# A change to a kernel

A Trainium2 kernel in Tile. Each change is traced through the code before it is run; then its result is given, and at the end why.

## The inputs

From the reference program:

~~~python
kernel_name = 'mk_xattn_ffn_d2_seqx_r8_2cb4d1'
~~~

The reference program's inputs, by name, type and shape:

~~~text
x: float32 [128, 64, 128]
ctx_768: float32 [128, 64, 96]
L0_xattn_q_w: float32 [128, 128]
L0_xattn_q_b: float32 [128]
L0_xattn_kv_w: float32 [96, 256]
L0_xattn_kv_b: float32 [256]
L0_xattn_proj_w: float32 [128, 128]
L0_xattn_proj_b: float32 [128]
L0_ffn_w1_w: float32 [512, 128]
L0_ffn_w1_s: float32 [512]
L0_ffn_w2_w: float32 [512, 128]
L0_ffn_w2_s: float32 [512]
L0_ffn_h1_w: float32 [512, 512]
L0_ffn_h1_s: float32 [512]
L0_ffn_h2_w: float32 [512, 512]
L0_ffn_h2_s: float32 [512]
L0_ffn_w3_w: float32 [128, 512]
L0_ffn_w3_s: float32 [128]
L1_xattn_w_q: float32 [128, 1024]
L1_xattn_w_k: float32 [96, 1024]
L1_xattn_w_v: float32 [96, 1024]
L1_xattn_w_out: float32 [1024, 128]
L1_xattn_b_out: float32 [128]
L1_ffn_router_w: float32 [8, 128]
L1_ffn_router_b: float32 [8]
L1_ffn_w1: float32 [8, 128, 512]
L1_ffn_b1: float32 [8, 512]
L1_ffn_w2: float32 [8, 512, 128]
L1_ffn_b2: float32 [8, 128]
L1_ffn_gamma: float32 [128]
L1_ffn_beta: float32 [128]
~~~

## The kernel

This version passes the check below. Lines that stand in the diff are not repeated here, as marked.

~~~python
from contextlib import ExitStack
import concourse.bass as bass
import concourse.tile as tile
from concourse import mybir
from concourse.masks import make_identity
from concourse._compat import with_exitstack
F32 = mybir.dt.float32
F32R = mybir.dt.float32r
BF = mybir.dt.bfloat16
AF = mybir.ActivationFunctionType
ALU = mybir.AluOpType
# ... lines 12 to 30 stand in the diff
            took = next(cur[1])
            if took is None:
                cur[0] = min(s[0] for s in live if s is not cur) + 1e-3
            else:
                cur[0] += took * cur[5]
        except StopIteration:
            cur[2] += 1
# ... lines 38 to 44 stand in the diff
    nc = tc.nc
    x_d, ctx_d = a["x"], a["ctx_768"]
    NT = x_d.shape[0] // 512
    xv = x_d.rearrange("(t c p) d -> t p c d", c=4, p=128)
# ... lines 49 to 177 stand in the diff
        stt = st([128, 4, 6], F32, "bst")
        mv = st([128, 4, 2], F32, "mv")
        for c in range(4):
            nc.vector.bn_stats(stt[:, c, :], src[:, c, :])
            nc.vector.bn_aggr(mv[:, c, :], stt[:, c, :])
        ve = st([128, 4], F32, "ve")
        nc.gpsimd.tensor_scalar(ve, mv[:, :, 1], EPS, None, ALU.add)
        rs = st([128, 4], F32, "rs")
        nc.gpsimd.tensor_tensor(rs, ve, mhalf, ALU.pow)
        for c in range(4):
            nc.vector.tensor_scalar(
                dst[:, c, :], src[:, c, :], mv[:, c, 0:1], rs[:, c : c + 1],
                ALU.subtract, ALU.mult,
            )
    def transposed(src, rows=128):
        t = ps("sm")
        for c in range(4):
            nc.tensor.transpose(t[0:rows, c * 128 : c * 128 + 128], src[:, c, :], ident)
        return t
    def split(t):
        v = st([128, 2, 512], F32R, "xs")
        nc.scalar.copy(v[:, 0, :], t)
        nc.vector.tensor_tensor(v[:, 1, :], t, v[:, 0, :].bitcast(F32), ALU.subtract)
        return v
    def passes(dst, pairs, first=True, last=True):
        pairs = [(w, x) for w, x in pairs if w is not None]
        for n, (w, x) in enumerate(pairs):
            mm(dst, lhsT=w, rhs=x, start=first and n == 0, stop=last and n == len(pairs) - 1)
    def sub(w, *idx):
        return None if w is None else w[idx]
    def three(dst, wh, wl, xh, xl, first=True, last=True):
        passes(dst, ((wh, xh), (wh, xl), (wl, xh)), first, last)
# ... lines 210 to 240 stand in the diff
        yield 1.0
        t = ps("mm")
        mm(t, lhsT=kv0[:, 0:128], rhs=cT, start=True, stop=True)
        kT = st([128, 512], F32, "kT")
        nc.scalar.copy(kT, t)
        yield 0.9
        t = transposed(xn)
        xT = st([128, 512], F32, "xT", 1)
        nc.scalar.copy(xT, t)
        yield 0.5
        t = ps("mm")
        for c in range(4):
            cs = slice(c * 128, c * 128 + 128)
            mm(t[:, cs], lhsT=cT[:, cs], rhs=kv0[:, 128:256], start=True, stop=True)
        for c in range(2):
            rows = slice(64 * c, 64 * c + 64)
            src = t[rows, :].rearrange("p (x d) -> p x d", d=8)
            if c:
                nc.scalar.copy(vbd[rows, :, c, 0:8], src)
            else:
                nc.vector.tensor_copy(vbd[rows, :, c, 0:8], src)
        yield 0.9
        t = ps("mm")
        mm(t, lhsT=qw0, rhs=xT, start=True, stop=True)
        qs = []
        for half in range(2):
            q = st([128, 4, 4, 64], F32, "q")
            tv = t[:, half * 256 : half * 256 + 256].rearrange("p (b q) -> p b q", b=4)
            for j in range(4):
                if j % 2:
                    nc.scalar.activation(q[:, :, j, :], tv, AF.Identity,
                                         bias=qbias[:, j : j + 1], scale=qscale[:, j : j + 1])
                else:
# ... lines 274 to 281 stand in the diff
                t = ps("sm")
                for b4 in range(4):
                    b = half * 4 + b4
                    for jp in range(2):
                        lhsT = top_half(qs[half][rows, b4, 2 * jp : 2 * jp + 2, :]
                                        .rearrange("p j q -> p (j q)"))
                        rhs = top_half(kT[rows, keys(b)])
# ... lines 289 to 303 stand in the diff
                rows = slice(32 * g, 32 * g + 32)
                t = ps("st")
                for u in range(2):
                    for c in range(2):
                        b = r * 4 + c * 2 + u
                        mm(t[64 * c : 64 * c + 64, u * 256 : u * 256 + 256],
# ... lines 310 to 327 stand in the diff
                g, j = h // 4, h % 4
                for u in range(2):
                    mm(o_t[64 * u : 64 * u + 64, :, h, :],
                       lhsT=pt[g][:, u * 256 + j * 64 : u * 256 + j * 64 + 64],
                       rhs=vbd[:, (r * 2 + u) * 16 + h, :, :], start=True, stop=True)
                if h == 7:
                    yield 0.5
            o_f = o[:, 0:288].rearrange("p (x d) -> p x d", d=9)
            rec = st([128, 32], F32, "rec")
            nc.vector.reciprocal(rec, o_f[:, :, 8])
            on = st([128, 2, 128], F32, "on")
            nc.vector.tensor_tensor(
# ... lines 340 to 346 stand in the diff
            oT = st([128, 2, 128], F32, "oT", 1)
            nc.scalar.copy(oT.rearrange("p c q -> p (c q)"), t[:, 0:256])
            yield 0.6
            t = ps("mm")
            for c in range(2):
                mm(t[:, c * 128 : c * 128 + 128], lhsT=oT[:, c, :], rhs=pj0, start=True, stop=True)
            Xc = X[:, r * 2 : r * 2 + 2, :].rearrange("p c d -> p (c d)")
            nc.vector.tensor_tensor(Xc, t[:, 0:256], Xc, ALU.add)
            yield 0.5
        done.add(("A0", i))
# ... lines 357 to 483 stand in the diff
                nc.scalar.activation(mT, t[0:16, 0:128], AF.Copy, scale=-1.0)
                nc.sync.dma_start(
                    out=y[96:97].rearrange("p b h q -> p (b h q)")
# ... lines 487 to 582 stand in the diff
        xn = st([128, 4, 128], F32, "xn")
        layer_norm(xn, tg)
# ... lines 585 to 612 stand in the diff
    from concourse.bass_utils import run_bass_kernel_spmd
    nc = bacc.Bacc("TRN2", target_bir_lowering=False, num_devices=1)
    arrays, args = {}, {}
    for name, v in layouts(inputs).items():
        arrays[f"in_{name}_dram"] = v
        args[name] = nc.dram_tensor(
            f"in_{name}_dram", v.shape, mybir.dt.from_np(v.dtype), kind="ExternalInput"
        ).ap()
    out = nc.dram_tensor("out_0_dram", args["x"].shape, F32, kind="ExternalOutput").ap()
    with tile.TileContext(nc) as tc:
        body(tc, args, out)
    r = run_bass_kernel_spmd(nc, [arrays], core_ids=[0])
    return r.results[0]["out_0_dram"].reshape(128, 64, 128)
~~~

## The check

Each version is built for the chip and then run in the instruction-level simulator with its race detector on. The run must end, and the outputs must be finite and agree with the reference within bounds. A version can fail by a data race, a semaphore race, a deadlock, NaN or inf, wrong values, a read of memory that it has not written, or a refusal by the build. The simulator fills memory that was never written with NaN and refuses most reads of bytes that still belong to an earlier tile. Tile gives a tile its slot at its first write; tiles of one tag take their slots in the order in which the code first writes them, while other ready work may be reordered; a deadlock over slots is found when the kernel is built.

## Change 1, to the kernel above

~~~diff
--- before.py
+++ after.py
@@ -12,19 +12,25 @@
 AX = mybir.AxisListType
 PSUM = bass.MemoryType.PSUM
 EPS = 1e-5
-TERN = True
-B = dict(X=5, xn=2, xs=3, cT=3, q=3, kT=1, pt=5, h=8, hf=3, y=2, va=2, oT1=2, on1=1, C=1)
-TT = 92.0
-OFF = dict(P=-20.0, A0=0.0, F0=110.0, A1a=220.0, A1b=240.0, F1=330.0)
-STR = dict(P=1.0, A0=3.0, F0=3.0, A1a=3.0, A1b=2.5, F1=2.0)
+AHEAD = 1
+LAG = {'ln': 1.0, 'sp': 0.63, 'q': 0.6, 'm0': 0.5, 'sh': 0.6, 'pv0': 0.39, 'on0': 0.45, 'oc0': 0.5, 'f0a': 0, 'f0h': 0.5, 'f0o': 0.5, 'm1': 0.3, 'pv1': 1.31, 'on1': 0.78, 'o1': 0.5, 'cs': 0.5, 'f1': 1.08}
+B = {'X': 4, 'xn': 2, 'xs': 2, 'cT': 3, 'q': 2, 'kT': 1, 'pt': 5, 'h': 6, 'hf': 3, 'y': 2, 'oT1': 2, 'on1': 1, 'C': 1}
+BG = dict(B, X=2, cT=1, pt=4, hf=2, xs=1, xn=1, y=1)
+PB = {'mm': 3, 'st': 2, 'sm': 3}
+TT = 95.0
+OFF = {'P': -11.5, 'A0': 0.0, 'F0': 93.2, 'A1a': 179.7, 'A1b': 216.5, 'F1': 316.9}
+STR = {'P': 1.0, 'A0': 3.0, 'F0': 3.07, 'A1a': 3.91, 'A1b': 2.48, 'F1': 4.7}
+TTG = 420.0
+OFFG = {'P': -20.0, 'A0': 0.0, 'F0': 90.0, 'A1a': 200.0, 'A1b': 215.0, 'F1': 360.0}
 def top_half(ap):
     v = ap.bitcast(BF)
     n = v.shape[-1]
     return v[..., 1:n:2]
-def merge(streams, n):
+def merge(streams, n, per):
     live = []
-    for fn, off, stretch in streams:
-        live.append([off, fn(0), 0, fn, off, stretch])
+    for fn, off, stretch, first in streams:
+        if first < n:
+            live.append([first * per + off, fn(first), first, fn, off, stretch])
     while live:
         cur = min(live, key=lambda s: s[0])
         try:
@@ -38,7 +44,7 @@
             if cur[2] == n:
                 live.remove(cur)
             else:
-                cur[0] = max(cur[0], cur[2] * TT + cur[4])
+                cur[0] = max(cur[0], cur[2] * per + cur[4])
                 cur[1] = cur[3](cur[2])
 @with_exitstack
 def body(ctx: ExitStack, tc: tile.TileContext, a: dict, out: bass.AP):
@@ -49,129 +55,148 @@
     cv = ctx_d.rearrange("(t c p) d -> t p c d", c=4, p=128)
     ov = out.rearrange("(t c p) d -> t p c d", c=4, p=128)
     wp = ctx.enter_context(tc.tile_pool(name="w", bufs=1))
-    psp = ctx.enter_context(tc.tile_pool(name="ps", bufs=1, space=PSUM))
-    PB = dict(mm=3, st=2, sm=3)
+    mm = nc.tensor.matmul
+    ALL = slice(None)
+    env = {}
+    state, unit, done = {}, {}, set()
     def ps(tag):
-        return psp.tile([128, 512], F32, tag=tag, bufs=PB[tag], name=tag)
-    mm = nc.tensor.matmul
+        return env["ps"].tile([128, 512], F32, tag=tag, bufs=PB[tag], name=tag)
+    def st(shape, dt, tag, bufs=2):
+        if tag in env["keep"]:
+            env["kept"] = env.get("kept", 0) + 1
+            return wp.tile(shape, dt, name=f"{tag}k{env['kept']}")
+        return env["sb"].tile(shape, dt, tag=tag, bufs=env["bufs"].get(tag, bufs), name=tag)
+    def after(what):
+        while what not in done and what[1] >= 0:
+            yield None
+    def rows(v):
+        return v.rearrange("(k p) o -> p k o", p=128)
+    def load(name, src, shape, eng=nc.sync, pool=wp):
+        t = pool.tile(shape, F32, name=name)
+        eng.dma_start(out=t, in_=src)
+        return t
+    def P(i):
+        yield from after(("F1", i - env["bufs"]["X"]))
+        yield from after(("C", i - env["bufs"]["C"]))
+        X = st([128, 4, 128], F32, "X")
+        nc.sync.dma_start(out=X, in_=xv[i])
+        C = st([128, 4, 96], F32, "C")
+        nc.sync.dma_start(out=C, in_=cv[i])
+        state[i] = dict(X=X, C=C)
+        done.add(("P", i))
+        yield 1
     setup = ExitStack()
-    stp = setup.enter_context(tc.tile_pool(name="stage", bufs=2))
+    stp = setup.enter_context(tc.tile_pool(name="stage", bufs=1))
+    env.update(keep=("X", "cT"), bufs=B,
+               sb=setup.enter_context(tc.tile_pool(name="sb0", bufs=1)),
+               ps=setup.enter_context(tc.tile_pool(name="ps0", bufs=1, space=PSUM)))
+    ahead = min(AHEAD, NT)
+    for _ in P(0):
+        pass
+    kv0 = wp.tile([97, 256], F32, name="kv0")
+    nc.scalar.dma_start(out=kv0[0:96, :], in_=a["L0_xattn_kv_w"])
+    nc.scalar.dma_start(out=kv0[96:97, :], in_=a["L0_xattn_kv_b"].unsqueeze(0))
+    qw0 = load("qw0", a["L0_xattn_q_w"], [128, 128], nc.scalar)
+    cols = load("cols", a["cols"], [128, 23])
+    w1s, w2s, h1s, h2s, fb1 = (cols[:, 4 * n : 4 * n + 4] for n in range(5))
+    qb, w3s, bo = cols[:, 20:21], cols[:, 21:22], cols[:, 22:23]
+    bias = load("bias", a["rows"].partition_broadcast(128), [128, 4, 128], nc.scalar)
+    pb0, fb2, gam, bet = (bias[:, n, :] for n in range(4))
+    tern = (("h1", rows(a["h1T"]), 4, 512), ("h2", rows(a["h2T"]), 4, 512),
+            ("w1", rows(a["w1T"]), 1, 512), ("w2", rows(a["w2T"]), 1, 512),
+            ("w3", rows(a["w3T"]), 4, 128))
+    staged = {}
+    for n, (name, src, k, m) in enumerate(tern):
+        staged[name] = load("s" + name, src, [128, k, m], (nc.sync, nc.scalar)[n % 2], stp)
+    wqk = stp.tile([128, 8, 224], F32, name="wqk")
+    nc.sync.dma_start(out=wqk[:, :, 0:128], in_=rows(a["wqT"]))
+    nc.scalar.dma_start(out=wqk[:, :, 128:224], in_=rows(a["wkT"]))
+    pj0 = load("pj0", a["L0_xattn_proj_w"], [128, 128])
+    swv = load("swv", a["L1_xattn_w_v"], [96, 1024], nc.sync, stp)
+    swo = load("swo", rows(a["L1_xattn_w_out"]), [128, 8, 128], nc.scalar, stp)
+    sf1 = load("sf1", a["L1_ffn_w1"][0], [128, 512], nc.sync, stp)
+    f2 = load("f2", rows(a["L1_ffn_w2"][0]), [128, 4, 128], nc.scalar)
     ident = wp.tile([128, 128], F32, name="ident")
     make_identity(nc, ident)
     identb = wp.tile([128, 128], BF, name="identb")
-    nc.vector.tensor_copy(identb, ident)
+    nc.gpsimd.tensor_copy(identb, ident)
+    ones = wp.tile([128, 1], F32, name="ones")
+    nc.gpsimd.memset(ones, 1.0)
     mhalf = wp.tile([128, 4], F32, name="mhalf")
     nc.gpsimd.memset(mhalf, -0.5)
-    def load(name, src, shape):
-        t = wp.tile(shape, F32, name=name)
-        nc.sync.dma_start(out=t, in_=src)
-        return t
-    def bcast(name, key):
-        n = a[key].shape[0]
-        t = wp.tile([128, n], F32, name=name)
-        nc.sync.dma_start(out=t, in_=a[key].partition_broadcast(128))
-        return t
-    def column(name, key, n=4):
-        t = wp.tile([128, n], F32, name=name)
-        nc.sync.dma_start(out=t, in_=a[key].rearrange("(c p) -> p c", p=128))
-        return t
     qscale = wp.tile([128, 4], F32, name="qscale")
     nc.vector.tensor_reduce(
         qscale, ident.rearrange("p (g j d) -> p j g d", g=4, j=4), AX.XY, ALU.add
     )
     nc.vector.tensor_scalar(qscale, qscale, 8.0 ** -0.5, None, ALU.mult)
-    qb = column("qb", "L0_xattn_q_b", 1)
     qbias = wp.tile([128, 4], F32, name="qbias")
     nc.vector.tensor_scalar(qbias, qscale, qb, None, ALU.mult)
-    qw0 = load("qw0", a["L0_xattn_q_w"], [128, 128])
-    kv0 = wp.tile([97, 256], F32, name="kv0")
-    nc.sync.dma_start(out=kv0[0:96, :], in_=a["L0_xattn_kv_w"])
-    nc.sync.dma_start(out=kv0[96:97, :], in_=a["L0_xattn_kv_b"].unsqueeze(0))
-    pj0 = load("pj0", a["L0_xattn_proj_w"], [128, 128])
-    pb0 = bcast("pb0", "L0_xattn_proj_b")
-    def split_weight(name, src, shape, low=True):
-        n = 1
-        for s in shape[1:]:
-            n *= s
-        hi = wp.tile(shape, F32R, name=name + "h")
-        lo = wp.tile(shape, F32R, name=name + "l") if low else None
-        stage = stp.tile([128, 2048], F32, tag="stage", name="stage")
-        v = stage[0 : shape[0], 0:n]
-        if len(shape) == 3:
-            v = v.rearrange("p (a b) -> p a b", b=shape[2])
-        nc.sync.dma_start(out=v, in_=src)
-        nc.scalar.copy(hi, v)
-        if low:
-            nc.vector.tensor_tensor(lo, v, hi.bitcast(F32), ALU.subtract)
-        return hi, lo
-    w1h, w1l = split_weight("w1", a["w1T"], [128, 512], not TERN)
-    w2h, w2l = split_weight("w2", a["w2T"], [128, 512], not TERN)
-    h1h, h1l = split_weight("h1", a["h1T"].rearrange("(k p) o -> p k o", p=128), [128, 4, 512], not TERN)
-    h2h, h2l = split_weight("h2", a["h2T"].rearrange("(k p) o -> p k o", p=128), [128, 4, 512], not TERN)
-    w1s = column("w1s", "L0_ffn_w1_s")
-    w2s = column("w2s", "L0_ffn_w2_s")
-    h1s = column("h1s", "L0_ffn_h1_s")
-    h2s = column("h2s", "L0_ffn_h2_s")
-    w3 = load("w3", a["w3T"].rearrange("(k p) o -> p k o", p=128), [128, 4, 128])
-    w3s = bcast("w3s", "L0_ffn_w3_s")
-    wq1 = stp.tile([128, 2048], F32, tag="stage", name="stage")
-    nc.sync.dma_start(
-        out=wq1[:, 0:1024].rearrange("p (k c) -> p k c", k=8),
-        in_=a["wqT"].rearrange("(k p) c -> p k c", p=128),
-    )
-    nc.sync.dma_start(
-        out=wq1[:, 1024:1792].rearrange("p (k c) -> p k c", k=8),
-        in_=a["wkT"].rearrange("(k p) c -> p k c", p=128),
-    )
-    ah = wp.tile([128, 16, 96], F32R, name="ah")
-    al = wp.tile([128, 16, 96], F32R, name="al")
-    for par in range(2):
-        for half in range(2):
-            t = ps("mm")
-            tv = t[:, 0:384].rearrange("p (h e) -> p h e", h=4)
-            for i in range(4):
-                k = half * 4 + i
-                r = slice(64 * par, 64 * par + 64)
-                mm(
-                    tv[:, i, :],
-                    lhsT=wq1[r, k * 128 : k * 128 + 128],
-                    rhs=wq1[r, 1024 + k * 96 : 1024 + k * 96 + 96],
-                    start=True,
-                    stop=True,
-                )
-            tmp = stp.tile([128, 384], F32, tag="a", name="tmp")
-            nc.scalar.activation(tmp, t[:, 0:384], AF.Copy, scale=0.125)
-            tm = tmp.rearrange("p (h e) -> p h e", h=4)
-            hs = slice(half * 8 + par, half * 8 + 8, 2)
-            nc.scalar.copy(ah[:, hs, :], tm)
-            nc.vector.tensor_tensor(al[:, hs, :], tm, ah[:, hs, :].bitcast(F32), ALU.subtract)
-    wvh, wvl = split_weight("wv", a["L1_xattn_w_v"], [96, 1024])
-    wo = load("wo", a["L1_xattn_w_out"].rearrange("(k p) o -> p k o", p=128), [128, 8, 128])
-    bo = bcast("bo", "L1_xattn_b_out")
-    f1h, f1l = split_weight("f1", a["L1_ffn_w1"][0], [128, 512])
-    fb1 = wp.tile([128, 4], F32, name="fb1")
-    nc.sync.dma_start(out=fb1, in_=a["L1_ffn_b1"][0].rearrange("(c p) -> p c", p=128))
-    f2 = load("f2", a["L1_ffn_w2"][0].rearrange("(k p) o -> p k o", p=128), [128, 4, 128])
-    fb2 = wp.tile([128, 128], F32, name="fb2")
-    nc.sync.dma_start(out=fb2, in_=a["L1_ffn_b2"][0].partition_broadcast(128))
-    gam = bcast("gam", "L1_ffn_gamma")
-    bet = bcast("bet", "L1_ffn_beta")
-    vbds = []
-    for i in range(1):
-        v = wp.tile([128, 64, 2, 9], F32, name=f"vbd{i}")
-        nc.gpsimd.memset(v, 0.0)
-        for r in range(2):
-            nc.gpsimd.memset(v[64 * r : 64 * r + 64, :, r, 8:9], 1.0)
-        vbds.append(v)
+    vbd = wp.tile([128, 64, 2, 9], F32, name="vbd")
+    nc.gpsimd.memset(vbd, 0.0)
+    for r in range(2):
+        nc.gpsimd.memset(vbd[64 * r : 64 * r + 64, :, r, 8:9], 1.0)
     m0s = []
     for i in range(2):
-        v = wp.tile([128, 128], BF, name=f"m0{i}")
+        v = wp.tile([128, 256], BF, name=f"m0{i}")
         nc.gpsimd.memset(v, 0.0)
         m0s.append(v)
-    setup.close()
-    sb = ctx.enter_context(tc.tile_pool(name="sb", bufs=1))
-    def st(shape, dt, tag, bufs=2):
-        return sb.tile(shape, dt, tag=tag, bufs=B.get(tag, bufs), name=tag)
+    va = wp.tile([128, 2, 8, 130], F32, name="va")
+    nc.gpsimd.memset(va, 0.0)
+    for r in range(2):
+        nc.gpsimd.memset(va[64 * r : 64 * r + 64, :, :, 65 * r + 64 : 65 * r + 65], 1.0)
+    high = {}
+    off = wp.tile([128, 8], F32, name="off")
+    flag = wp.tile([1, 1], F32, name="flag")
+    flagi = wp.tile([1, 1], mybir.dt.int32, name="flagi")
+    ah = wp.tile([128, 12, 128], F32R, name="ah")
+    al = wp.tile([128, 12, 128], F32R, name="al")
+    split_weights = {}
+    def hi_lo(name, src, shape):
+        hi = wp.tile(shape, F32R, name=name + "h")
+        lo = wp.tile(shape, F32R, name=name + "l")
+        nc.scalar.copy(hi, src)
+        nc.vector.tensor_tensor(lo, src, hi.bitcast(F32), ALU.subtract)
+        split_weights[name] = hi, lo
+    def weights(_):
+        for n, (name, _, k, m) in enumerate(tern):
+            t = staged[name]
+            hi = wp.tile([128, k, m], F32R, name=name + "h")
+            nc.scalar.copy(hi, t)
+            tf, hf = (v.rearrange("p k m -> p (k m)") for v in (t, hi.bitcast(F32)))
+            diff = stp.tile([128, 2048], F32, tag="diff", name="diff")
+            nc.vector.scalar_tensor_tensor(diff[:, 0 : k * m], tf, 1.0, hf, ALU.mult,
+                                           ALU.not_equal, accum_out=off[:, n : n + 1])
+            high[name] = hi
+            yield 2
+        t = ps("sm")
+        mm(t[0:1, 0:5], lhsT=ones, rhs=off[:, 0:5], start=True, stop=True)
+        nc.vector.tensor_reduce(flag, t[0:1, 0:5], AX.X, ALU.add)
+        nc.vector.tensor_scalar(flagi, flag, 1.0, None, ALU.min)
+        yield 1
+        for g in range(4):
+            tmp = stp.tile([128, 384], F32, tag="tmp", bufs=2, name="tmp")
+            for e in range(2):
+                t = ps("mm")
+                tv = t[:, 0:192].rearrange("p (h e) -> p h e", h=2)
+                r = slice(64 * e, 64 * e + 64)
+                for h in range(2):
+                    k = g * 2 + h
+                    mm(tv[:, h, :], lhsT=wqk[r, k, 0:128], rhs=wqk[r, k, 128:224],
+                       start=True, stop=True)
+                nc.scalar.activation(tmp.rearrange("p (h e c) -> p e h c", h=2, e=2)[:, e], tv,
+                                     AF.Copy, scale=0.125)
+            for src, cs in ((tmp[:, 0:288], slice(0, 96)), (tmp[:, 288:384], slice(96, 128))):
+                src = src.rearrange("p (k e) -> p k e", k=3)
+                hi, lo = ah[:, 3 * g : 3 * g + 3, cs], al[:, 3 * g : 3 * g + 3, cs]
+                nc.scalar.copy(hi, src)
+                nc.vector.tensor_tensor(lo, src, hi.bitcast(F32), ALU.subtract)
+            yield 2
+        hi_lo("wv", swv, [96, 1024])
+        yield 1
+        hi_lo("wo", swo, [128, 8, 128])
+        yield 1
+        hi_lo("f1", sf1, [128, 512])
+        yield 1
     def bc(t):
         return t.unsqueeze(1).broadcast_to([128, 4, 128])
     def layer_norm(dst, src):
@@ -210,31 +235,18 @@
     def keys(b):
         n = (b // 4 * 4 + b % 2 * 2 + b % 4 // 2) * 64
         return slice(n, n + 64)
-    ALL = slice(None)
-    state = {}
-    unit = {}
-    done = set()
-    def after(what):
-        while what not in done:
-            yield None
-    def P(i):
-        X = st([128, 4, 128], F32, "X")
-        nc.sync.dma_start(out=X, in_=xv[i])
-        C = st([128, 4, 96], F32, "C")
-        nc.sync.dma_start(out=C, in_=cv[i])
-        state[i] = dict(X=X, C=C)
-        done.add(("P", i))
-        yield 1
     def A0(i):
         yield from after(("P", i))
+        yield from after(("A1b", i - env["bufs"]["cT"]))
         s = state[i]
         X, C = s["X"], s["C"]
-        vbd, m0T = vbds[i % len(vbds)], m0s[i % 2]
+        m0T = m0s[i % 2]
         t = transposed(C, 96)
         cT = st([97, 512], F32, "cT")
         s["cT"] = cT
         nc.gpsimd.memset(cT[96:97, :], 1.0)
         nc.scalar.copy(cT[0:96, :], t[0:96, :])
+        done.add(("C", i))
         xn = st([128, 4, 128], F32, "xn")
         layer_norm(xn, X)
         nc.gpsimd.tensor_tensor(X, X, bc(pb0), ALU.add)
@@ -274,8 +286,8 @@
                     nc.vector.tensor_scalar(q[:, :, j, :], tv, qb, qscale[:, j : j + 1],
                                             ALU.add, ALU.mult)
             qs.append(q)
-        yield 1.5
-        m0 = st([128, 4, 16], F32, "m0")
+        yield 0.9 + LAG["q"]
+        m0 = st([128, 2, 4, 8], F32, "m0")
         for half in range(2):
             for g in range(4):
                 rows = slice(32 * g, 32 * g + 32)
@@ -289,15 +301,17 @@
                         u = (b4 * 2 + jp) * 64
                         mm(t[:, u : u + 64], lhsT=lhsT, rhs=rhs, start=True, stop=True)
                 nc.vector.tensor_reduce(
-                    m0[:, g, half * 8 : half * 8 + 8],
-                    t.rearrange("p (u k) -> p u k", k=64), AX.X, ALU.max,
+                    m0[:, :, g, half * 4 : half * 4 + 4].rearrange("p j b -> p b j"),
+                    t.rearrange("p (b j k) -> p b j k", j=2, k=64), AX.X, ALU.max,
                 )
                 yield 0.25
-        yield 0.5
+        yield LAG["m0"]
         t = ps("sm")
-        nc.tensor.transpose(t[0:64, 0:128], m0.rearrange("p g u -> p (g u)"), ident)
-        nc.scalar.activation(m0T[0:64, :], t[0:64, 0:128], AF.Copy, scale=-1.0)
-        yield 0.5
+        for jp in range(2):
+            nc.tensor.transpose(t[0:32, jp * 128 : jp * 128 + 128],
+                                m0[:, jp].rearrange("p g b -> p (g b)"), ident)
+        nc.scalar.activation(m0T[0:32, :], t[0:32, 0:256], AF.Copy, scale=-1.0)
+        yield LAG["sh"]
         for r in range(2):
             pt = []
             for g in range(4):
@@ -310,18 +324,16 @@
                            lhsT=kT[rows, keys(b)],
                            rhs=qs[r][rows, c * 2 + u, :, :].rearrange("p j q -> p (j q)"),
                            start=True, stop=False)
-                    for jp in range(2):
-                        for c in range(2):
-                            x = g * 16 + (r * 4 + c * 2 + u) * 2 + jp
-                            n = u * 256 + jp * 128
-                            mm(t[64 * c : 64 * c + 64, n : n + 128],
-                               lhsT=identb[:, x : x + 1].broadcast_to([128, 64]), rhs=m0T,
-                               start=False, stop=(jp == 1))
+                    for c in range(2):
+                        x = g * 8 + r * 4 + c * 2 + u
+                        mm(t[64 * c : 64 * c + 64, u * 256 : u * 256 + 256],
+                           lhsT=identb[:, x : x + 1].broadcast_to([128, 64]), rhs=m0T,
+                           start=False, stop=True)
                 p = st([128, 512], F32, "pt")
                 nc.scalar.activation(p, t, AF.Exp)
                 pt.append(p)
                 yield 1.2
-            yield 0.4
+            yield LAG["pv0"]
             o = ps("sm")
             o_t = o[:, 0:288].rearrange("p (c h d) -> p c h d", c=2, h=16)
             for h in range(16):
@@ -340,7 +352,7 @@
                 on.rearrange("p c (h d) -> p (c h) d", d=8), o_f[:, :, 0:8],
                 rec.unsqueeze(2).broadcast_to([128, 32, 8]), ALU.mult,
             )
-            yield 1.0
+            yield 0.5 + LAG["on0"]
             t = ps("sm")
             for c in range(2):
                 nc.tensor.transpose(t[:, c * 128 : c * 128 + 128], on[:, c, :], ident)
@@ -357,127 +369,123 @@
     def F0(i):
         yield from after(("A0", i))
         X = state[i]["X"]
+        (w1h, w1l), (w2h, w2l), (h1h, h1l), (h2h, h2l), (w3h, w3l) = (
+            env["w"][k] for k in ("w1", "w2", "h1", "h2", "w3"))
         xn = st([128, 4, 128], F32, "xn")
         layer_norm(xn, X)
-        yield 1.0
+        yield LAG["ln"]
         xs = split(transposed(xn))
         xh, xl = xs[:, 0, :], xs[:, 1, :]
-        yield 0.8
-        h = []
-        for f in range(4):
-            fs = slice(f * 128, f * 128 + 128)
-            t1 = ps("mm")
-            three(t1, w1h[:, fs], sub(w1l, ALL, fs), xh, xl)
-            sl = st([128, 512], F32, "hf")
-            nc.scalar.activation(sl, t1, AF.Silu, scale=w1s[:, f : f + 1])
-            t2 = ps("mm")
-            three(t2, w2h[:, fs], sub(w2l, ALL, fs), xh, xl)
-            hf = st([128, 512], F32, "hf")
-            nc.vector.scalar_tensor_tensor(hf, t2, w2s[:, f : f + 1], sl, ALU.mult, ALU.mult)
-            hk = st([128, 2, 512], F32R, "h")
-            nc.scalar.copy(hk[:, 0, :], hf)
-            nc.gpsimd.tensor_tensor(hk[:, 1, :], hf, hk[:, 0, :].bitcast(F32), ALU.subtract)
-            h.append(hk)
+        yield LAG["sp"]
+        def hidden(hf):
+            hk = st([128, 2, 2, 256], F32R, "h")
+            nc.scalar.copy(hk[:, 0], hf)
+            nc.gpsimd.tensor_tensor(hk[:, 1], hf, hk[:, 0].bitcast(F32), ALU.subtract)
+            return hk
+        hs = []
+        for half in range(2):
+            toks = slice(half * 256, half * 256 + 256)
+            h = []
+            for fp in range(2):
+                t1, t2 = ps("mm"), ps("mm")
+                sl, hf = (st([128, 2, 256], F32, "hf") for _ in range(2))
+                for e in range(2):
+                    f = fp * 2 + e
+                    fs, es = slice(f * 128, f * 128 + 128), slice(e * 256, e * 256 + 256)
+                    three(t1[:, es], w1h[:, 0, fs], sub(w1l, ALL, 0, fs), xh[:, toks], xl[:, toks])
+                    nc.scalar.activation(sl[:, e, :], t1[:, es], AF.Silu, scale=w1s[:, f : f + 1])
+                for e in range(2):
+                    f = fp * 2 + e
+                    fs, es = slice(f * 128, f * 128 + 128), slice(e * 256, e * 256 + 256)
+                    three(t2[:, es], w2h[:, 0, fs], sub(w2l, ALL, 0, fs), xh[:, toks], xl[:, toks])
+                    nc.vector.scalar_tensor_tensor(hf[:, e, :], t2[:, es], w2s[:, f : f + 1],
+                                                   sl[:, e, :], ALU.mult, ALU.mult)
+                h.append(hidden(hf))
+                yield 0.9
+            hs.append(h)
+        yield LAG["f0a"]
+        for wh, wl, sc in ((h1h, h1l, h1s), (h2h, h2l, h2s)):
+            for half in range(2):
+                h, h2 = hs[half], []
+                for fp in range(2):
+                    t = ps("mm")
+                    hf = st([128, 2, 256], F32, "hf")
+                    for e in range(2):
+                        f = fp * 2 + e
+                        fs, es = slice(f * 128, f * 128 + 128), slice(e * 256, e * 256 + 256)
+                        for k in range(4):
+                            three(t[:, es], wh[:, k, fs], sub(wl, ALL, k, fs),
+                                  h[k // 2][:, 0, k % 2, :], h[k // 2][:, 1, k % 2, :],
+                                  k == 0, k == 3)
+                            if k % 2:
+                                yield 0.45
+                        nc.scalar.activation(hf[:, e, :], t[:, es], AF.Gelu,
+                                             scale=sc[:, f : f + 1])
+                    h2.append(hidden(hf))
+                hs[half] = h2
+                yield LAG["f0h"]
+        t = ps("mm")
+        hf = st([128, 2, 256], F32, "hf")
+        for half in range(2):
+            h, es = hs[half], slice(half * 256, half * 256 + 256)
+            for k in range(4):
+                three(t[:, es], w3h[:, k, :], sub(w3l, ALL, k), h[k // 2][:, 0, k % 2, :],
+                      h[k // 2][:, 1, k % 2, :], k == 0, k == 3)
+            nc.scalar.activation(hf[:, half, :], t[:, es], AF.Copy, scale=w3s)
             yield 0.9
+        yield LAG["f0o"]
+        t = ps("sm")
+        for c in range(4):
+            nc.tensor.transpose(t[:, c * 128 : c * 128 + 128],
+                                hf[:, c // 2, c % 2 * 128 : c % 2 * 128 + 128], ident)
+        Xf = X.rearrange("p c d -> p (c d)")
+        nc.vector.tensor_tensor(Xf, t, Xf, ALU.add)
+        done.add(("F0", i))
         yield 0.5
-        for wh, wl, sc, last in ((h1h, h1l, h1s, False), (h2h, h2l, h2s, True)):
-            h2 = []
-            for f in range(4):
-                fs = slice(f * 128, f * 128 + 128)
-                t = ps("mm")
-                for k in range(4):
-                    three(t, wh[:, k, fs], sub(wl, ALL, k, fs), h[k][:, 0, :], h[k][:, 1, :],
-                          k == 0, k == 3)
-                    yield 0.45
-                if last:
-                    if f % 2 == 0:
-                        h2.append(st([128, 2, 512], F32, "h"))
-                    nc.scalar.activation(h2[-1][:, f % 2, :], t, AF.Gelu, scale=sc[:, f : f + 1])
-                else:
-                    hf = st([128, 512], F32, "hf")
-                    nc.scalar.activation(hf, t, AF.Gelu, scale=sc[:, f : f + 1])
-                    hk = st([128, 2, 512], F32R, "h")
-                    nc.scalar.copy(hk[:, 0, :], hf)
-                    nc.gpsimd.tensor_tensor(hk[:, 1, :], hf, hk[:, 0, :].bitcast(F32),
-                                            ALU.subtract)
-                    h2.append(hk)
-            h = h2
-            yield 0.5
-        t = ps("mm")
-        for c in range(4):
-            for k in range(4):
-                mm(t[:, c * 128 : c * 128 + 128],
-                   lhsT=h[k // 2][:, k % 2, c * 128 : c * 128 + 128],
-                   rhs=w3[:, k, :], start=(k == 0), stop=(k == 3))
-            yield 0.9
-        tmp = st([128, 4, 128], F32, "hf")
-        nc.vector.tensor_tensor(tmp, t.rearrange("p (c d) -> p c d", c=4), bc(w3s), ALU.mult)
-        nc.gpsimd.tensor_tensor(X, X, tmp, ALU.add)
-        done.add(("F0", i))
-        yield 0.1
     def A1a(i):
         yield from after(("F0", i))
         s = state[i]
         X, cT = s["X"], s["cT"]
-        cS = st([96, 2, 512], F32R, "cS", 1)
-        for r in range(2):
-            cs = slice(r * 256, r * 256 + 256)
-            cN = cT[0:96, cs].rearrange("p (u c k) -> p c u k", u=2, c=2)
-            hi = cS[:, 0, cs].rearrange("p (c u k) -> p c u k", u=2, c=2)
-            lo = cS[:, 1, cs].rearrange("p (c u k) -> p c u k", u=2, c=2)
-            nc.scalar.copy(hi, cN)
-            nc.gpsimd.tensor_tensor(lo, cN, hi.bitcast(F32), ALU.subtract)
         xn = st([128, 4, 128], F32, "xn")
         layer_norm(xn, X)
-        yield 1.0
+        yield LAG["ln"]
         xs = split(transposed(xn))
-        nc.gpsimd.tensor_tensor(X, X, bc(bo), ALU.add)
-        yield 0.8
+        yield LAG["sp"]
         for half in range(2):
             toks = slice(half * 256, half * 256 + 256)
             for hg in range(2):
+                n = i * 4 + half * 2 + hg
+                yield from after(("scores", n - env["bufs"]["y"]))
                 y = st([97, 4, 8, 64], F32, "y")
-                for hp in range(4):
+                for w in range(3):
                     t = ps("mm")
                     for e in range(2):
-                        h = hg * 8 + 2 * hp + e
-                        three(t[0:96, e * 256 : e * 256 + 256], ah[:, h, :], al[:, h, :],
+                        k = hg * 6 + 2 * w + e
+                        three(t[:, e * 256 : e * 256 + 256], ah[:, k, :], al[:, k, :],
                               xs[:, 0, toks], xs[:, 1, toks])
+                    h0, h1 = ((0, 1), (2, 4), (5, 6))[w]
+                    nc.scalar.copy(
+                        y[0:96, :, h0 : h1 + 1 : h1 - h0, :].rearrange("p b h q -> p h b q"),
+                        t[0:96, :].rearrange("p (h b q) -> p h b q", h=2, b=4))
                     for e in range(2):
-                        src = t[0:96, e * 256 : e * 256 + 256].rearrange("p (b q) -> p b q", b=4)
-                        if e:
-                            nc.scalar.copy(y[0:96, :, 2 * hp + e, :], src)
-                        else:
-                            nc.vector.tensor_copy(y[0:96, :, 2 * hp + e, :], src)
-                    yield 0.7
-                va = st([128, 2, 8, 65], F32, "va")
-                nc.gpsimd.memset(va[:, :, :, 64:65], 1.0)
-                for c in range(2):
-                    tk = slice(half * 256 + c * 128, half * 256 + c * 128 + 128)
-                    t = ps("mm")
-                    ns = slice(hg * 512, hg * 512 + 512)
-                    passes(t, ((cS[:, 0, tk], wvh[:, ns]), (cS[:, 0, tk], wvl[:, ns]),
-                               (cS[:, 1, tk], wvh[:, ns])))
-                    src = t.rearrange("p (h d) -> p h d", h=8)
-                    if c:
-                        nc.scalar.copy(va[:, c, :, 0:64], src)
-                    else:
-                        nc.vector.tensor_copy(va[:, c, :, 0:64], src)
+                        k = (2 * w + e) % 3
+                        nc.vector.tensor_copy(
+                            y[32 * k : 32 * k + 32, :, 3 + (2 * w + e) // 3 * 4, :],
+                            t[96:128, e * 256 : e * 256 + 256].rearrange("p (b q) -> p b q", b=4))
                     yield 0.65
                 m1 = st([128, 16], F32, "m1")
                 for b2 in range(2):
                     t = ps("sm")
                     for u in range(8):
                         b4, hp = b2 * 2 + u // 4, u % 4
-                        b = half * 4 + b4
                         lhsT = top_half(y[0:96, b4, 2 * hp : 2 * hp + 2, :]
                                         .rearrange("p h q -> p (h q)"))
-                        rhs = top_half(cT[0:96, keys(b)])
+                        rhs = top_half(cT[0:96, keys(half * 4 + b4)])
                         mm(t[:, u * 64 : u * 64 + 64], lhsT=lhsT, rhs=rhs, start=True, stop=True)
                     nc.vector.tensor_reduce(m1[:, b2 * 8 : b2 * 8 + 8],
                                             t.rearrange("p (u k) -> p u k", k=64), AX.X, ALU.max)
                     yield 0.25
-                yield 0.3
+                yield LAG["m1"]
                 t = ps("sm")
                 nc.tensor.transpose(t[0:16, 0:128], m1, ident)
                 mT = st([16, 128], F32, "mT")
@@ -487,96 +495,132 @@
                     .rearrange("p (r x) -> p r x", x=128),
                     in_=mT,
                 )
-                unit[i, half, hg] = y, va
-                done.add(("A1a", i, half, hg))
+                unit[n] = y
+                done.add(("A1a", n))
                 yield 0.1
     def A1b(i):
-        yield from after(("A1a", i, 0, 0))
+        yield from after(("A1a", i * 4))
         s = state[i]
         X, cT = s["X"], s["cT"]
+        woh, wol = split_weights["wo"]
+        wvh, wvl = split_weights["wv"]
+        cS = st([96, 2, 512], F32R, "cS", 1)
+        nc.scalar.copy(cS[:, 0, :], cT[0:96, :])
+        nc.gpsimd.tensor_tensor(cS[:, 1, :], cT[0:96, :], cS[:, 0, :].bitcast(F32), ALU.subtract)
+        yield LAG["cs"]
         for half in range(2):
-            oTs = [st([128, 8, 128], F32, "oT1") for _ in range(2)]
+            oTs = []
             for hg in range(2):
-                yield from after(("A1a", i, half, hg))
-                y, va = unit.pop((i, half, hg))
+                n = i * 4 + half * 2 + hg
+                yield from after(("A1a", n))
+                y = unit.pop(n)
+                for u in range(2):
+                    tk = slice(half * 256 + u * 128, half * 256 + u * 128 + 128)
+                    t = ps("mm")
+                    ns = slice(hg * 512, hg * 512 + 512)
+                    passes(t, ((cS[:, 0, tk], wvh[:, ns]), (cS[:, 0, tk], wvl[:, ns]),
+                               (cS[:, 1, tk], wvh[:, ns])))
+                    for c in range(2):
+                        rows = slice(64 * c, 64 * c + 64)
+                        dst = va[rows, u, :, 65 * c : 65 * c + 64]
+                        src = t[rows, :].rearrange("p (h d) -> p h d", h=8)
+                        if c:
+                            nc.scalar.copy(dst, src)
+                        else:
+                            nc.vector.tensor_copy(dst, src)
+                    yield 0.65
                 pts = []
-                for c in range(2):
+                for u in range(2):
                     t = ps("st")
-                    for r in range(2):
-                        b4 = 2 * c + r
-                        b = half * 4 + b4
-                        mm(t[64 * r : 64 * r + 64, :], lhsT=cT[:, keys(b)],
+                    for c in range(2):
+                        b4 = 2 * c + u
+                        mm(t[64 * c : 64 * c + 64, :], lhsT=cT[:, keys(half * 4 + b4)],
                            rhs=y[:, b4, :, :].rearrange("p h q -> p (h q)"),
                            start=True, stop=True)
                     pt = st([128, 512], F32, "pt")
                     nc.scalar.activation(pt, t, AF.Exp)
                     pts.append(pt)
                     yield 0.9
+                done.add(("scores", n))
+                yield LAG["pv1"]
+                on = st([128, 2, 8, 64], F32, "on1")
+                for h0, h1 in ((0, 3), (3, 6), (6, 8)):
+                    o = ps("sm")
+                    w = h1 - h0
+                    o_t = o[:, 0 : w * 130].rearrange("p (h x) -> p h x", x=130)
+                    for h in range(h0, h1):
+                        for u in range(2):
+                            mm(o_t[64 * u : 64 * u + 64, h - h0, :],
+                               lhsT=pts[u][:, h * 64 : h * 64 + 64], rhs=va[:, u, h, :],
+                               start=True, stop=True)
+                    o_c = o[:, 0 : w * 130].rearrange("p (h c d) -> p h c d", c=2, d=65)
+                    rec = st([128, 3, 2], F32, "rec1")
+                    nc.vector.reciprocal(rec[:, 0:w], o_c[:, :, :, 64])
+                    nc.vector.tensor_tensor(
+                        on[:, :, h0:h1, :].rearrange("p c h d -> p h c d"), o_c[:, :, :, 0:64],
+                        rec[:, 0:w].unsqueeze(3).broadcast_to([128, w, 2, 64]), ALU.mult)
+                    yield 0.27 * w
+                yield LAG["on1"]
+                oT = st([128, 2, 4, 256], F32R, "oT1")
                 for c in range(2):
-                    pt = pts[c]
-                    on = st([128, 8, 64], F32, "on1")
-                    for h0 in (0, 4):
-                        o = ps("sm")
-                        o_t = o[:, 0:260].rearrange("p (h d) -> p h d", d=65)
-                        for h in range(4):
-                            for r in range(2):
-                                rows = slice(64 * r, 64 * r + 64)
-                                mm(o_t[rows, h, :],
-                                   lhsT=pt[rows, (h0 + h) * 64 : (h0 + h) * 64 + 64],
-                                   rhs=va[rows, c, h0 + h, :], start=True, stop=True)
-                        rec = st([128, 4], F32, "rec1")
-                        nc.vector.reciprocal(rec, o_t[:, :, 64])
-                        nc.vector.tensor_tensor(
-                            on[:, h0 : h0 + 4, :], o_t[:, :, 0:64],
-                            rec.unsqueeze(2).broadcast_to([128, 4, 64]), ALU.mult)
-                        yield 0.6
-                    yield 0.5
-                    onf = on.rearrange("p (k h) d -> p k (h d)", h=2)
+                    onf = on[:, c].rearrange("p (k h) d -> p k (h d)", h=2)
                     t = ps("sm")
                     for k in range(4):
                         nc.tensor.transpose(t[:, k * 128 : k * 128 + 128], onf[:, k, :], ident)
-                    dst = oTs[c][:, hg * 4 : hg * 4 + 4, :].rearrange("p k t -> p (k t)")
-                    if c:
-                        nc.scalar.copy(dst, t)
-                    else:
-                        nc.vector.tensor_copy(dst, t)
+                    src = t.rearrange("p (k q) -> p k q", k=4)
+                    hi, lo = (oT[:, e, :, c * 128 : c * 128 + 128] for e in range(2))
+                    nc.scalar.copy(hi, src)
+                    nc.vector.tensor_tensor(lo, src, hi.bitcast(F32), ALU.subtract)
                     yield 0.45
+                oTs.append(oT)
+            t = ps("mm")
+            for k in range(8):
+                oT = oTs[k // 4]
+                three(t[:, 0:256], woh[:, k, :], wol[:, k, :], oT[:, 0, k % 4, :],
+                      oT[:, 1, k % 4, :], k == 0, k == 7)
+                if k % 2:
+                    yield 0.65
+            ot = st([128, 2, 256], F32, "hf")[:, 0, :]
+            nc.scalar.activation(ot, t[:, 0:256], AF.Identity, bias=bo)
+            yield LAG["o1"]
+            t = ps("sm")
             for c in range(2):
-                t = ps("mm")
-                for k in range(8):
-                    mm(t[:, 0:128], lhsT=oTs[c][:, k, :], rhs=wo[:, k, :],
-                       start=(k == 0), stop=(k == 7))
-                    if k == 3:
-                        yield 0.9
-                Xc = X[:, half * 2 + c, :]
-                nc.vector.tensor_tensor(Xc, t[:, 0:128], Xc, ALU.add)
-                yield 0.9
+                nc.tensor.transpose(t[:, c * 128 : c * 128 + 128], ot[:, c * 128 : c * 128 + 128],
+                                    ident)
+            Xc = X[:, half * 2 : half * 2 + 2, :].rearrange("p c d -> p (c d)")
+            nc.vector.tensor_tensor(Xc, t[:, 0:256], Xc, ALU.add)
+            yield 0.25
         done.add(("A1b", i))
     def F1(i):
         yield from after(("A1b", i))
         X = state[i]["X"]
+        f1h, f1l = split_weights["f1"]
         tg = st([128, 4, 128], F32, "tg", 1)
         layer_norm(tg, X)
-        yield 1.0
+        yield LAG["ln"]
         xs = split(transposed(tg))
         nc.gpsimd.tensor_tensor(tg, tg, bc(fb2), ALU.add)
         nc.gpsimd.tensor_tensor(X, X, bc(bet), ALU.add)
-        yield 0.8
-        h = []
-        for f in range(4):
-            fs = slice(f * 128, f * 128 + 128)
-            t = ps("mm")
-            three(t, f1h[:, fs], f1l[:, fs], xs[:, 0, :], xs[:, 1, :])
-            if f % 2 == 0:
-                h.append(st([128, 2, 512], F32, "h"))
-            nc.scalar.activation(h[-1][:, f % 2, :], t, AF.Relu, bias=fb1[:, f : f + 1])
-            yield 0.65
-        yield 0.3
+        yield LAG["sp"]
+        hs = []
+        for half in range(2):
+            toks = slice(half * 256, half * 256 + 256)
+            h = st([128, 4, 256], F32, "h")
+            for fp in range(2):
+                t = ps("mm")
+                for e in range(2):
+                    f = fp * 2 + e
+                    fs, es = slice(f * 128, f * 128 + 128), slice(e * 256, e * 256 + 256)
+                    three(t[:, es], f1h[:, fs], f1l[:, fs], xs[:, 0, toks], xs[:, 1, toks])
+                    nc.scalar.activation(h[:, f, :], t[:, es], AF.Relu, bias=fb1[:, f : f + 1])
+                yield 0.65
+            hs.append(h)
+        yield LAG["f1"]
         t = ps("mm")
         for c in range(4):
             for k in range(4):
                 mm(t[:, c * 128 : c * 128 + 128],
-                   lhsT=h[k // 2][:, k % 2, c * 128 : c * 128 + 128],
+                   lhsT=hs[c // 2][:, k, c % 2 * 128 : c % 2 * 128 + 128],
                    rhs=f2[:, k, :], start=(k == 0), stop=(k == 3))
             yield 0.9
         nc.vector.tensor_tensor(tg, t.rearrange("p (c d) -> p c d", c=4), tg, ALU.add)
@@ -585,28 +629,59 @@
         nc.gpsimd.tensor_tensor(xn, xn, bc(gam), ALU.mult)
         nc.gpsimd.tensor_tensor(xn, xn, X, ALU.add)
         nc.sync.dma_start(out=ov[i], in_=xn)
-        del state[i]
+        done.add(("F1", i))
         yield 0.1
-    fns = dict(P=P, A0=A0, F0=F0, A1a=A1a, A1b=A1b, F1=F1)
-    merge([(fns[k], OFF[k], STR[k]) for k in fns], NT)
+    for i in range(1, ahead):
+        for _ in P(i):
+            pass
+    merge([(A0, 0.0, 1.0, 0), (weights, 3.0, 1.0, ahead - 1)], ahead, 3.0)
+    general = nc.values_load(flagi, min_val=0, max_val=1,
+                             skip_runtime_bounds_check_because="a minimum with 1 of a count")
+    setup.close()
+    begun = dict(state), set(done)
+    def layers(low, bufs, per, offs):
+        state.clear()
+        done.clear()
+        state.update({k: dict(v) for k, v in begun[0].items()})
+        done.update(begun[1])
+        pools = ExitStack()
+        env.update(ps=pools.enter_context(tc.tile_pool(name=f"ps{low}", bufs=1, space=PSUM)),
+                   w={k: (v, None) for k, v in high.items()}, keep=(), bufs=bufs)
+        if low:
+            lwp = pools.enter_context(tc.tile_pool(name="low", bufs=1))
+            with tc.tile_pool(name="lowstage", bufs=2) as lsp:
+                for name, src, k, m in tern:
+                    t = lsp.tile([128, k, m], F32, tag="t", name="t")
+                    nc.sync.dma_start(out=t, in_=src)
+                    lo = lwp.tile([128, k, m], F32R, name=name + "l")
+                    nc.vector.tensor_tensor(lo, t, high[name].bitcast(F32), ALU.subtract)
+                    env["w"][name] = high[name], lo
+        env["sb"] = pools.enter_context(tc.tile_pool(name=f"sb{low}", bufs=1))
+        merge([(fn, offs[k], STR[k], first) for k, fn, first in (
+            ("P", P, ahead), ("A0", A0, ahead), ("F0", F0, 0), ("A1a", A1a, 0), ("A1b", A1b, 0),
+            ("F1", F1, 0))], NT, per)
+        pools.close()
+    with tc.If(general == 0) as cmp:
+        layers(False, B, TT, OFF)
+    with cmp.Else():
+        layers(True, BG, TTG, OFFG)
 def layouts(inputs):
     import numpy as np
     d = {k: np.asarray(v) for k, v in inputs.items()}
     p = {k: d[k] for k in (
-        "L0_xattn_q_w", "L0_xattn_q_b", "L0_xattn_kv_w", "L0_xattn_kv_b", "L0_xattn_proj_w",
-        "L0_xattn_proj_b",
-        "L0_ffn_w1_s", "L0_ffn_w2_s", "L0_ffn_h1_s", "L0_ffn_h2_s", "L0_ffn_w3_s",
-        "L1_xattn_w_v", "L1_xattn_w_out", "L1_xattn_b_out", "L1_ffn_w1", "L1_ffn_b1",
-        "L1_ffn_w2", "L1_ffn_b2", "L1_ffn_gamma", "L1_ffn_beta")}
+        "L0_xattn_q_w", "L0_xattn_kv_w", "L0_xattn_kv_b", "L0_xattn_proj_w", "L1_xattn_w_v",
+        "L1_xattn_w_out", "L1_ffn_w1", "L1_ffn_w2")}
     p["x"] = d["x"].reshape(-1, 128)
     p["ctx_768"] = d["ctx_768"].reshape(-1, 2, 2, 64 * 96).transpose(0, 2, 1, 3).reshape(-1, 96)
-    p["w1T"] = d["L0_ffn_w1_w"].T
-    p["w2T"] = d["L0_ffn_w2_w"].T
-    p["h1T"] = d["L0_ffn_h1_w"].T
-    p["h2T"] = d["L0_ffn_h2_w"].T
-    p["w3T"] = d["L0_ffn_w3_w"].T
+    for k in ("w1", "w2", "h1", "h2", "w3"):
+        p[k + "T"] = d[f"L0_ffn_{k}_w"].T
     p["wqT"] = d["L1_xattn_w_q"].T
     p["wkT"] = d["L1_xattn_w_k"].T
+    p["cols"] = np.concatenate([v.reshape(-1, 128) for v in (
+        d["L0_ffn_w1_s"], d["L0_ffn_w2_s"], d["L0_ffn_h1_s"], d["L0_ffn_h2_s"], d["L1_ffn_b1"][0],
+        d["L0_xattn_q_b"], d["L0_ffn_w3_s"], d["L1_xattn_b_out"])]).T
+    p["rows"] = np.stack([d["L0_xattn_proj_b"], d["L1_ffn_b2"][0], d["L1_ffn_gamma"],
+                          d["L1_ffn_beta"]])
     return {k: np.ascontiguousarray(v) for k, v in p.items()}
 def kernel(**inputs):
     import concourse.bacc as bacc
~~~

### Trace

1. Hunks in order.
- Constants: new `B`, `BG`, `PB` (mm 3, st 2, sm 3 banks), offsets. `merge` gains `first`, `per`.
- Setup: pools `stage` (bufs 1), `sb0`, `ps0`. `P(0)` and `A0(0)` run before a new `tc.If`. `X` and `cT` of tile 0 are kept in `wp`. New `cols`, `bias`, `va`, `off`, `flag`, `flagi`. `ah`/`al` become [128,12,128].
- `A0`: `m0` [128,2,4,8], `m0T` [128,256], one shift matmul per `c`.
- `F0`: token halves of 256, two groups per `mm` bank, `w3` as `lhsT`, transpose back.
- `A1a`: packed heads, copies out of partitions 96:128.
- `A1b`: `cS` and `va` filled here, block-diagonal PV, split `oT1`, `ot` under tag `hf`.
- `F1`: halves. Tail: `values_load`, `If`/`Else`, each tracing `layers`. `layouts`: `cols`, `rows`.

2. Shapes of `cols`: 4+4+4+4+4+1+1+1 = 23 rows of 128, transposed, so columns 20, 21, 22 are `qb`, `w3s`, `bo`. With `w3h` and `woh` as `lhsT`, output features lie on partitions, so `scale=w3s` and `bias=bo` are correct per-partition operands. `A1b` assigns `rows` locally and never calls the helper of that name.

3. SBUF in setup, KiB per partition. `wp`: X 2, cT 2, kv0 1, qw0 0.5, bias 2, pj0 0.5, f2 2, ident pair 0.75, vbd 4.5, m0s 1, va 8.1, ah/al 12, highs 8+8+2+2+2 = 22, wv 8, wo 8, f1 4, about 79. `stage`: 22+7+4+4+2+diff 8+tmp 3 = 50. `sb0`: C 1.5, xn 4, kT 2, xT 2, q 8, pt 10, on 2, oT 1, small 1, about 32. Total 161, under about 208.

4. SBUF, `If` branch: X 8, C 1.5, xn 4, xs 8, cT 6, q 8, kT 2, xT 2, pt 10, h 6×4 = 24, hf 6, y 16, oT1 16, on1 4, cS 4, tg 2, on 2, oT 1, mT 1, small about 1.5: about 127. With 79 that is about 206, near the limit. In bytes: `wp` 2048+2048+1024+512+92+2048+512+2048+512+256+4+16+16+16+4608+1024+8320+32+4+4+12288+22528+8192+8192+4096 = 80440. `sb`: 8192+1536+4096+8192+6144+8192+2048+2048+10240+24576+6144+16384+16384+4096+4096+2048+2048+1024+1024 = 128512, plus bst 192, mv 64, ve/rs 64, m0 512, rec 256, m1 128, rec1 48 = 129776. Sum 210216. The Trainium skill, SBUF — State Buffer, gives about 208 KiB usable, about 212,800 bytes. That leaves about 2.5 KiB for padding of some 20 small tiles. It fits narrowly. `Else`: lows 22528, and `BG` saves X 4096, cT 4096, pt 2048, hf 2048, xs 4096, xn 2048, y 8192 = 26624, so that branch is smaller.

5. Can tag `h` (6 slots) deadlock in `F0`? Stage one writes 4 tiles (2 per half). Layer h1, half 0 writes 2 more, reading only half 0's pair, whose last matmuls precede the second write; the pair is then released. Half 1 writes 2 into those slots. The peak is 5 if nothing else holds `h`. `F1` holds 2 `h` tiles until its `f2` matmuls. Timing, `If`: `F0` sums about 1+0.63+3.6+4×(3.6+0.5)+1.8+1 = 24.4, ×3.07 = 75, spanning 93 to 168 plus 95i, phase 93 to 73 modulo 95. `F1` starts at 316.9, phase 32; its `h` writes begin after 1.63×4.7 = 7.7 (phase 40) and are read until about phase 40+12+5+17 = 74. These overlap `F0`'s h1/h2 layers.

6. That overlap counted. `F0` stage one ends at phase 93+16-95 = 14. Layer blocks of 12.6 follow: h1 half 0 at 14–27, h1 half 1 at 27–39, h2 half 0 at 39–52, h2 half 1 at 52–64. At phase 40 `F0` holds 4. `F1` takes one at 40 (5), the second at 40+6 = 46. `F0`'s h2 half 0 writes `hk` at 39+5.5 = 45 (6 live). `F1`'s second tile at 46 is the seventh. The old half 0 pair is freed only after the fp 1 matmuls of `F0`, issued 45–50. The `F1` Relu waits on ScalarE. Those matmuls read only the old pair and need an `mm` bank, so two slots free if TensorE runs them. Later, at 50: `F0` holds new0a, old1 pair, `F1` two, new0b: 6. At 58: new1a is a seventh, old1 pair still needed by fp 1. Live: new0a, new0b, old1a, old1b, F1a, F1b. The write waits for `F1`'s `f2` matmuls or for fp 1's matmuls. Those need `mm` banks and not `h`; fp 1's Gelu needs an `hf` slot (3), one held by the waiting `hidden`.

7. Step 5 assumed `F1` starts on its offset; `after(("A1b", i))` can delay it. `A1b` per half: two groups of 1.3+1.8+1.31+2.16+0.78+0.9 = 8.25, plus 2.6+0.75, giving 19.85; two halves plus 0.5 is 40.2, ×2.48 = 99.7. That exceeds `TT` 95, so `A1b` drifts 4.7 later each tile, and `F1` with it, across 16 tiles, throttled by `after(("F1", i - 4))` and `after(("A1b", i - 3))`. In the overlap, a blocked `h` write is relieved by matmuls that need no `h` slot, and Tile may reorder ready work. The strictest rule, first writes per tag in code order, could close a cycle through `mm`: `F1`'s first write of its `f2` bank comes after `F0`'s banks. `F0`'s banks are freed by Gelu into `hf`; up to 3 `hf` tiles wait on `h`. Matmuls of fp 1 always follow within one bank, freeing two slots. No certain cycle appears; a possible one remains.

8. PSUM groups. Two groups share an `mm` bank by `es`, but run in sequence: the second `start` clears bits only, by the Trainium skill, PSUM — Partial Sum Buffer, and the first half's data stays. Tile orders the ScalarE read against the later write in the bank. In `A0`, per `u`, `start=True` for c = 0, 1 hits different quadrants, then the shift accumulates before u = 1 starts. In `weights`, each row group `e` has its own tile. `A1b` PV now contracts over 128 rows, removing row tiles in one bank.

9. Shift index: `m0[:, jp]` transposed gives row g*8+b, columns (j q) at jp*128, so `m0T` columns are (jp, j, q), matching `qs` order; `x = g*8 + b` ≤ 31. Rows 32:128 are memset 0.

10. Head packing. `tmp` holds (h e c), head 2k+e, k = 2g+h, so four heads 4g..4g+3. Chunks 3g..3g+2 carry heads 0–2 in columns 0:96 and thirds of head 3. With k = hg*6+2w+e: local chunks 0,1,2 are heads 0,1,2; 3,4,5 are heads 4,5,6, matching ((0,1),(2,4),(5,6)). Thirds go to head 3+(n//3)*4, partitions 32*(n%3). All 96 rows of 8 heads are written. The copies move 32 partitions from 96 to 0, 32, 64, aligned single-input; whether that move is allowed, the Trainium skill does not say for `tensor_copy`.

11. `va` and scores. `pts[u]` rows 64c hold keys of b4 = 2c+u. `keys(b4)`: n = u*2+c, columns u*128+c*64, equal to `tk` row 64c. Output partitions 64u, block c, gives token c*128+u*64 = b4*64. Off-diagonal zeros and ones are memset once, never overwritten. Widths 3×130 = 390 ≤ 512. `oT` columns c*128 give half tokens in order.

12. Branch flag. `off[:, 0:5]` is written by five `accum_out`. Either branch computes the same result, `Else` adding low parts. `begun` restores X and cT of tile 0 from `wp`, which stay open. `("C",0)`, `("A0",0)` are in `done`. `y` waits on `("scores", n-2)` in the `If` branch and on `("scores", n-1)` in `Else`, and `A1b` needs only `("A1a", n)`: these two do not stall each other in tracing.

13. Weighing. No index or bank fault was found. Risks in order: a build refusal (space margin of about 2.5 KiB, `If` with `values_load`), then a slot deadlock on `h`. The riskiest new access is `t[96:128, ...]` into `y[32*k : 32*k+32]`, covered fully by `k = (2 * w + e) % 3`. The forecast is a pass.

Verdict before the run: it passes the check (chance of passing: 62 in 100).

### Result

The version passed the check.

## Why change 1 passed

A near version deadlocked:

~~~text
DeadlockException: Deadlock detected!
Tile cT_7640 (needed by I-7641, InstMemset from kernel.py::244) is waiting for a slot of tag 'cT' (without tag= or offset=, a tile's tag is its name) of pool 'sbFalse' (bufs=3); all of that tag's slots are held by cT_3715, cT_5015, cT_6330.
Tile cS_8378 (needed by I-8379, InstTensorCopy from kernel.py::504) is waiting for a slot of tag 'cS' (without tag= or offset=, a tile's tag is its name) of pool 'sbFalse' (bufs=1); all of that tag's slots are held by cS_7019.
[cut]
~~~

From that version to this one:

~~~diff
--- before.py
+++ after.py
@@ -77,4 +77,6 @@
         return t
     def P(i):
+        yield from after(("F1", i - env["bufs"]["X"]))
+        yield from after(("C", i - env["bufs"]["C"]))
         X = st([128, 4, 128], F32, "X")
         nc.sync.dma_start(out=X, in_=xv[i])
@@ -236,4 +238,5 @@
     def A0(i):
         yield from after(("P", i))
+        yield from after(("A1b", i - env["bufs"]["cT"]))
         s = state[i]
         X, C = s["X"], s["C"]
@@ -244,4 +247,5 @@
         nc.gpsimd.memset(cT[96:97, :], 1.0)
         nc.scalar.copy(cT[0:96, :], t[0:96, :])
+        done.add(("C", i))
         xn = st([128, 4, 128], F32, "xn")
         layer_norm(xn, X)
@@ -626,4 +630,5 @@
         nc.gpsimd.tensor_tensor(xn, xn, X, ALU.add)
         nc.sync.dma_start(out=ov[i], in_=xn)
+        done.add(("F1", i))
         yield 0.1
     for i in range(1, ahead):
~~~

The first tag that the message names is `cT`, three slots in the `If` branch. Tile i's `cT` is read until the score matmuls of `A1b(i)` (`lhsT=cT[:, keys(half * 4 + b4)]`). `A1b` now lasts 40.2 × 2.48 = 99.7 against `TT` 95, so it drifts later with each tile.

The rule comes from the check's terms, the code and the message: a slot frees only after its readers, and tiles of one tag are first written in code order. `yield from after(("A1b", i - env["bufs"]["cT"]))` holds `A0(i)` until `A1b(i-3)` is fully written, so every reader of the reused slot precedes the new write.

The near version lacked that line and the two waits in `P`. cT_7640 waits while cT_3715, cT_5015 and cT_6330 hold all three slots. The message does not say which tile this is. The ids lie an even 1300 or so apart, so the holders are hardly tiles 1 to 3: by the offsets no `A1b` or `F1` is traced between `A0(1)` and `A0(2)`, so that gap would be much smaller. By the offsets `A0(4)` starts at 380 and `A1b(1)` ends near 416, an overlap of 36 that grows by 4.7 with each tile. Likely the `mm`, `sm` and `st` tiles of a later `A0(i)`, stuck on `cT`, stood ahead of those `A1b(i-3)` still needed; that also keeps cS_7019 live, blocking cS_8378. The message is cut, so the cycle is not fully named, and this line alone was not run.

The earlier kernel also had three `cT` slots and no wait. Its `A1b` took 31.6 × 2.5 = 79, under `TT` 92, so it did not drift; but `A0(3)` at 276 still began before `A1b(0)` ended at 319, so the offsets alone did not keep the rule. Why that constant overlap did no harm is not shown.

The trace in hindsight. The trace passed the kernel without testing the place that broke the near version. Step 7 came closest: it found the drift (99.7 against 95) and quoted `after(("A1b", i - 3))`, but only as a throttle, never counting the `cT` slots it guards. Steps 5 to 7 went to tag `h`; their close, "No certain cycle appears", was a guess about scheduling. Step 4's 210216 bytes holds, though its padding margin was a guess. The result settles, for build and simulator only, the space margin, the `h` deadlock, `If` with `values_load`, and step 10's copies from `t[96:128, ...]`; behaviour on the chip is not run.

To carry over. When a change moves or lengthens interleaved streams, take each tag that one stream writes and a later stream reads, and check that the write of tile i is placed after the last reader of tile i − bufs. Look for a wait in the code that forces this rather than relying on offsets, above all where a stream runs longer than the period.
